# A change to a kernel

A Trainium2 kernel in raw Bass. Each change is traced through the code before it is run; then its result is given, and at the end why.

## The inputs

The reference program's inputs, by name, type and shape:

~~~text
x: float32 [8, 256, 512]
ctx_2048: float32 [8, 256, 512]
mask_BxS2_ff1: float32 [8, 256]
L0_xattn_Wq: float32 [512, 512]
L0_xattn_bq: float32 [512]
L0_xattn_Wk: float32 [512, 512]
L0_xattn_bk: float32 [512]
L0_xattn_Wv: float32 [512, 512]
L0_xattn_bv: float32 [512]
L0_xattn_Wqf: float32 [64, 32]
L0_xattn_Wkf: float32 [64, 32]
L0_xattn_Wo: float32 [512, 512]
L0_xattn_bo: float32 [512]
L0_ffn_w_gate: float32 [2048, 512]
L0_ffn_w_up: float32 [2048, 512]
L0_ffn_w_down: float32 [512, 2048]
L0_ffn_subln_weight: float32 [2048]
~~~

## The kernel

This version passes the check below. Parts that the changes do not touch are left out, as marked.

~~~python
from contextlib import ExitStack
from itertools import groupby
import numpy as np
import concourse.bass as bass
from concourse import mybir
from concourse.alu_op_type import AluOpType as ALU
ACT = mybir.ActivationFunctionType
F32 = mybir.dt.float32
F32R = mybir.dt.float32r
BF16 = mybir.dt.bfloat16
AX_X = mybir.AxisListType.X
P = 128
NB = 8
T = 256
H = 512
KC = H // P
NP = 8
FI = 2048
HF = FI // 2
VW = 66
VP = 68
NT = NB * T // P
WARM = 13
TERNARY_AFTER = ((2, "keys"), (3, "values"), (5, "kv"))
Y_ON_DVE = (0, 1, 2, 3, 4, 6, 8, 10, 11, 15, 16, 17, 18, 19, 21, 22, 23, 24, 26, 28, 30)
YK_ON_DVE = (1, 3, 4, 5, 6, 8, 10, 11, 12, 14, 15, 16, 17, 18, 19, 20, 22, 23, 25, 26, 28, 30)
YB_ON_ACT = (1, 3, 9, 13, 16, 17, 18, 19, 20, 21, 22, 25, 27, 28, 29)
HIGH_BANKS = (27, 29, 31)
HALVED = (14, 15)
FLOW = (
    "X0@6 V0.4 X1@7 V4.8 V8.12 L1 V12.18 W0.0@6 W0.1@7 Q0@0123 V18.24 A0@0123 K7 P6 F7 X2@5 S0@4 P7 X3@4 S1@5 W1.0@6 W1.1@7",
    "G0.0 Q1 U0.0 A1 G0.1 U0.1 G1.0 S2 U1.0 L2 X4 X5 G1.1 U1.1 W2.0 W2.1 S3 G2.0",
    "U2.0 Q2 G2.1 U2.1 L3 D0 A2 G3.0 U3.0 D1 X6 G3.1 U3.1 X7 S4 S5 W3.0 D2@3 W3.1",
    "G4.0 L4 U4.0 Q3 G4.1 U4.1 A3 G5.0 U5.0 X8 G5.1 D3 X9 S6 U5.1 S7 W4.1 D4@3 W4.0",
    "G6.0 Q4 U6.0 G6.1 A4 U6.1 D5 G7.0 U7.0 L5 X10 S8 X11 G7.1 U7.1 S9 W5.1 D6 L6",
    "W5.0 G8.0 Q5 U8.0 A5 G8.1 U8.1 D7 G9.0 X12 U9.0 G9.1 S10 X13 U9.1 S11 W6.0 D8@1 W6.1",
    "G10.0 Q6 L7 U10.0 A6 G10.1 U10.1 X14 X15 G11.0 S12 U11.0 W7.0 G11.1 S13 U11.1 W7.1",
    "G12.0 U12.0 Q7 D9@1 A7 G12.1 U12.1 D10 S14 S15 G13.0 U13.0 G13.1 U13.1 G14.0 U14.0 G14.1 U14.1 G15.0 U15.0 G15.1 U15.1 D11@3 D12 D13@0 D14@1 D15@45",
)
MAGIC = 12582912.0
COST = {
    "pe": {"kT#.#.#.#": 0.1135, "v#.#.#.#": 0.2285, "kf#.#.#.#": 0.027, "kv#.#.#.#": 0.06, "qT#.#.#.#": 0.117, "qf#.#.#.#": 0.0535,
           "pr#.#.#": 0.229, "at#.#.#.#.#": 0.055, "G#.#": 0.2157, "G#.#.#.#": 0.2157, "U#.#": 0.2157, "U#.#.#.#": 0.2157, "D#.#": 0.2157,
           "xT#.#": 0.109},
    "act": {
        "R#": 0.91, "RR#": 0.96, "Wk.hi#": 0.54, "Wo.hi#": 0.96, "Wq.hi#": 0.96, "Wv.hi#": 0.54, "ctx#.hi#": 0.95,
        "kT#.#.all": 0.36,  "kv#.#": 0.2, "oT#.#.hi": 0.49, "dy#.#": 0.49, "dr#.#": 0.49,
        "qT#.#.all": 0.36, "qf#.#.rows": 0.48, "w#.#.abs": 1.91, "w#.#.fma": 1.99, "xT#.hi": 0.48, "xq#.m": 0.71,
        "yk#": 1.15, "zz#": 1.05,
    },
    "dve": {
        "Wk.lo#": 0.61, "Wo.lo#": 1.16, "Wq.lo#": 1.14, "Wv.lo#": 0.67, "Y#": 1.13, "Z#": 1.14, "am#": 0.6, "ctx#.lo#": 1.13,
        "dt#.#": 0.62, "du#.#": 0.62, "kf#.#.rows": 0.65,
        "ln#.#.agg": 0.09, "ln#.#.bst": 0.6, "oT#.#.lo": 0.6, "on#.#": 0.6, "sx#": 0.12,
        "sy#": 0.08, "v#.#.rows": 0.61, "w#.#.min": 1.14, "w#.#.tern": 0.6, "w#.mean": 0.06, "w#.scale": 0.14, "w#.sum": 0.07, "x#.#": 0.6,
        "xT#.lo": 0.6, "xm#": 0.46, "xn#": 0.46, "xq#.b": 0.33, "y#": 0.66, "y#.#": 0.39, "yb#": 0.6, "yk#": 0.72, "ym#": 1.13,
        "zeros": 0.24,
    },
    "pool": {
        "CW": 0.25, "Y#": 2.33, "c#": 0.22, "cc#": 0.1, "cm#": 0.03, "crs#": 0.18, "kk#": 0.1, "kvh#": 1.5, "kvl#": 1.52,
        "ln#.#.rstd": 0.53, "ln#.#.var": 0.1, "mx#": 0.29, "ones": 0.09, "rs#": 0.47, "so#": 0.16, "ss#": 0.11, "sx#": 0.25, "sxi#": 0.2,
# ... lines 62 to 64 left out
LAND = {"xqT#": 2.5, "yqT#": 4.3, "yqT#.#": 3.2}
SLACK = 0.1
URGENT = {}
HOLDS = ("Y", "xbo")
HELD = ("kk", "xn", "xm", "yb", "yk")
def kind(name):
    return "".join("#" if d else "".join(g) for d, g in groupby(name, str.isdigit))
class Plan:
    def __init__(self):
        self.steps = []
        self.index = {}
    def add(self, lane, name, cost, waits, fn, dma=None):
        waits = [w for w in waits if w]
        assert name not in self.index, name
        self.index[name] = len(self.steps)
        self.steps.append((lane, name, cost, waits, fn, dma))
        return name
    def queues(self):
# ... lines 83 to 87 left out
        for i, (lane, _, _, waits, _, _) in enumerate(self.steps):
# ... lines 89 to 93 left out
        busy = [COST.get(s[0], {}).get(kind(s[1]), s[2]) for s in self.steps]
        late = [0.2 if s[0] == "pe" else 0.17 for s in self.steps]
        need = [1e9] * n
        t = 0.0
        for i in lanes["pe"]:
            need[i] = t
            t += busy[i]
        level = [i for i in range(n) if not missing[i]]
        before = list(missing)
# ... lines 103 to 114 left out
        free = {lane: 1.9 if lane == "act" else 0.0 for lane in lanes}
# ... lines 116 to 118 left out
        for _ in range(n):
# ... lines 120 to 142 left out
            if dma is None:
                free[lane] = t + busy[i]
                end = t + busy[i] + late[i]
                if lane == "pool" and name.startswith(HOLDS):
                    held = (t, t + busy[i])
            elif kind(name) in LAND:
                free[lane] = t + 0.47
                end = t + LAND[kind(name)]
            else:
                free[lane] = t + 0.47
                moved = max(moved, t + 1.0) + cost
                end = moved + 1.1
            for u in users[i]:
                missing[u] -= 1
                due[u] = max(due[u], end - (0.08 if self.steps[u][0] == lane != "pe" and dma is None else 0.0))
                if not missing[u] and self.steps[u][0] != "pe":
                    open_[self.steps[u][0]].append(u)
        return out
    def emit(self, nc, block, sems, dma_sems):
        order = self.queues()
        wanted = {w for s in self.steps for w in s[3]}
        at = {}
        for lane, q in order.items():
            count = 0
            for i in q:
                _, name, _, _, _, dma = self.steps[i]
                if dma is None:
                    if name in wanted:
                        count += 1
                        at[name] = (sems[lane], count)
        issued = {}
        for lane, q in order.items():
            for i in q:
                _, name, _, _, _, dma = self.steps[i]
                if dma is not None:
                    issued[dma] = issued.get(dma, 0) + 16
                    at[name] = (dma_sems[dma], issued[dma])
        def run(lane, eng):
            seen = {}
            for i in order.get(lane, []):
                _, name, _, waits, fn, dma = self.steps[i]
                need = {}
                for w in waits:
                    s, v = at[w]
                    if need.get(s, (0, None))[0] < v:
                        need[s] = (v, w)
                for s, (v, _) in need.items():
                    if seen.get(s, 0) < v:
                        eng.wait_ge(s, v)
                        seen[s] = v
                last = fn(eng)
                if dma is not None:
                    last.then_inc(dma_sems[dma], 16)
                elif name in at:
                    last.then_inc(sems[lane], 1)
        block.tensor(lambda e: run("pe", e))
        block.scalar(lambda e: run("act", e))
        block.vector(lambda e: run("dve", e))
        block.gpsimd(lambda e: run("pool", e))
        def sync(e):
            run("sp", e)
            e.wait_ge(dma_sems["out"], issued["out"])
        block.sync(sync)
def xattn_bitffn_kernel(nc, x_d, ctx_d, wk_d, wv_d, wq_d, wo_d, feat_d, small_d, bv_d, bo_d, g_d, wg_d, wu_d, wd_d, out_d):
    pl = Plan()
    add = pl.add
    dma_names = ["xqT0", "xqT1", "xqT2", "yqT0", "yqT1", "yqT2", "yqT3"] + [f"yqH{i}.{hh}" for i in HALVED for hh in range(2)]
    with ExitStack() as es:
        def sb(name, shape, dt):
            return es.enter_context(nc.sbuf_tensor(name, shape, dt))
        ps = es.enter_context(nc.psum_tensor("ps", [P, 8, 512], F32))
        small = sb("small", [P, 152], F32)
        eye, bq, bk, mask = small[:, 0:128], small[:, 128:132], small[:, 132:136], small[:, 136:152]
        kvc = sb("kvc", [P, NB, NP, 33], F32)
        cm = sb("cm", [P, 4], F32)
        wsum = sb("wsum", [P, 12], F32)
        wst = sb("wst", [P, 16], F32)
        st = sb("st", [P, 2, NT, 6], F32)
        mv = sb("mv", [P, 2, NT, 2], F32)
        lnv = sb("lnv", [P, 2, NT], F32)
        rstd = sb("rstd", [P, 2, NT], F32)
        tk = sb("tk", [P, 18, NT], F32)
        AM, SXI, SX, SX3, CC, C2, S0, S1, SS, VE, RS, CRS, M0, M1, MX, SYI, SO, KK = range(18)
        sy = sb("sy", [P, NT], F32)
        es.enter_context(nc.sbuf_tensor("pad352", [P, 88], F32, side="right"))
        fkr = es.enter_context(nc.sbuf_tensor("fkr", [P, 384], F32, side="right"))
        with ExitStack() as queries:
            wqh = queries.enter_context(nc.sbuf_tensor("wqh", [P, KC, H], F32R, side="right"))
            wql = queries.enter_context(nc.sbuf_tensor("wql", [P, KC, H], F32R, side="right"))
        yqTq = es.enter_context(nc.sbuf_tensor("yqTq", [P, 16, P], BF16, side="right"))
        es.enter_context(nc.sbuf_tensor("kept", [P, 3072], F32, side="right"))
        woh = sb("woh", [P, KC, H], F32R)
        wol = sb("wol", [P, KC, H], F32R)
        with ExitStack() as keys_place:
            kT = keys_place.enter_context(nc.sbuf_tensor("kT", [P, 1024], F32))
        qoh = sb("qoh", [P, 1024], F32R)
        qol = sb("qol", [P, 1024], F32R)
        tern = [sb(n, [P, 4 * FI], BF16) for n in ("tg", "tu", "td")]
        g_b = sb("g_b", [P, FI], F32)
        bo_b = sb("bo_b", [P, H], F32)
        xs = sb("xs", [P, NT, H], F32)
        xn = sb("xn", [P, 2, H], F32)
        top = es.enter_context(ExitStack())
        with ExitStack() as upper:
            kT_last = upper.enter_context(nc.sbuf_tensor("kT_last", [P, 1024], F32))
            qT = upper.enter_context(nc.sbuf_tensor("qT", [P, 1024], F32))
            upper.enter_context(nc.sbuf_tensor("low1", [P, 1024], F32))
            rows_of = upper.enter_context(nc.sbuf_tensor("rows_of", [P, 2, H], F32))
        aph = top.enter_context(nc.sbuf_tensor("aph", [P, 2048], F32R))
        apl = top.enter_context(nc.sbuf_tensor("apl", [P, 2048], F32R))
        with ExitStack() as early:
            def sbk(name, shape, dt):
                return early.enter_context(nc.sbuf_tensor(name, shape, dt))
# ... lines 256 to 262 left out
        def sbt(name, shape, dt):
            return top.enter_context(nc.sbuf_tensor(name, shape, dt))
        qf = sbt("qf", [P, 2048], F32)
        rb = sbt("rb", [P, HF], F32)
        zb = sbt("zb", [P, 3, HF], F32)
        xq32 = sbt("xq32", [P, H], F32)
        xqb = sbt("xqb", [P, H], BF16)
        xqT = sbt("xqT", [P, 3, KC, P], BF16)
        yqb = sbt("yqb", [P, FI], BF16)
        yqT2 = sbt("yqT", [P, 2, 16, P], BF16)
        top.close()
        yqTe = sb("yqTe", [P, 2, 16, P], BF16)
        rbe = sb("rbe", [P, HF], F32)
        zbe = sb("zbe", [P, HF], F32)
        LATE = NT - 3
        zuser = {}
        for u in range(2 * NT):
            zuser[u] = u % 3 if u < 2 * NT - 6 else {26: 2, 27: 3, 28: 0, 29: 1, 30: 2, 31: 3}[u]
        def zbuf(u):
            z = zuser[u]
            before = [w for w in range(u) if zuser[w] == z]
            return zbe[:, :] if z == 3 else zb[:, z, :], before[-1] if before else None
        def yqT(i):
            return yqTq[:, :, :] if i == NT - 1 else yqTe[:, i - LATE, :, :] if i in (LATE, LATE + 1) else yqT2[:, i % 2, :, :]
        def f32(ap):
            return ap.bitcast(F32)
        def dma(name, mb, waits, out, in_, sem):
            if sem not in dma_names:
                dma_names.append(sem)
            return add("sp", name, 2.9 * mb, waits, lambda e: e.dma_start(out, in_), sem)
        def mm(name, cost, waits, out, lhsT, rhs, start, stop):
            return add("pe", name, cost, waits, lambda e: e.matmul(out, lhsT, rhs, start=start, stop=stop))
        def act(name, cost, waits, out, in_, func, **kw):
            return add("act", name, cost, waits, lambda e: e.activation(out, in_, func, **kw))
        def tt(lane, name, cost, waits, out, a, b, op):
            return add(lane, name, cost, waits, lambda e: e.tensor_tensor(out, a, b, op))
        def ts(lane, name, cost, waits, out, a, s1, s2, op0, op1):
            return add(lane, name, cost, waits, lambda e: e.tensor_scalar(out, a, s1, s2, op0, op1))
        def stt(name, cost, waits, out, a, s, b, op0, op1):
            return add("dve", name, cost, waits, lambda e: e.scalar_tensor_tensor(out, a, s, b, op0, op1))
        def recip(name, cost, waits, out, a):
            return add("dve", name, cost, waits, lambda e: e.reciprocal(out, a))
        def products(tag, cost, waits, out, left, right, first=True, last=True):
            (lh, ll), (rh, rl) = left, right
            mm(tag + ".0", cost, waits, out, lh, rh, first, False)
            mm(tag + ".1", cost, [], out, lh, rl, False, False)
            return mm(tag + ".2", cost, [], out, ll, rh, False, last)
        add("pool", "cm0", 0.05, [], lambda e: e.memset(cm[:, 0:1], MAGIC))
        add("pool", "cm2", 0.05, [], lambda e: e.memset(cm[:, 2:3], -MAGIC))
        add("pool", "cm3", 0.05, [], lambda e: e.memset(cm[:, 3:4], 1e-8))
        add("pool", "cm1", 0.05, [], lambda e: e.memset(cm[:, 1:2], -0.5))
        act("table", 0.2, ["cm3"], wst[:, 13:14], cm[:, 3:4], ACT.Abs_reciprocal_sqrt)
        add("pool", "ones", 0.2, [], lambda e: e.memset(vt[:, :, :, :].rearrange("p a b (c d) -> p a b c d", c=2)[:, :, :, :, 32:34], 1.0))
        slot = [xs[:, 4 * s:4 * s + 4, :].rearrange("p a b -> p (a b)") for s in range(4)]
        slot_user = [[], [], [], []]
        def load_slot(name, s, src):
            return dma(name, 1.0, slot_user[s], slot[s], src, f"slot{s}")
        def split(tag, s, n, hi, lo, loads, war=()):
            w = FI // n
            slot_user[s] = []
            for h in range(n):
                c = slice(w * h, w * h + w)
                waits = [loads[h % len(loads)], *war]
                hh = act(f"{tag}.hi{h}", 0.06 + w * 8.7e-4, waits, hi[:, c], slot[s][:, c], ACT.Copy)
                slot_user[s].append(tt("dve", f"{tag}.lo{h}", 0.07 + w * 1.04e-3, [hh] + waits, lo[:, c], slot[s][:, c], f32(hi[:, c]), ALU.subtract))
            return slot_user[s]
        def flat(t):
            return t[:, :, :].rearrange("p a b -> p (a b)")
        bank_user = {b: [] for b in range(8)}
        listed = []
        open_banks = set()
        turn = [0]
        end1 = f"kv{NB - 1}.7.1.1"
        def ctx_load(b, n=1):
            w = KC * T // n
            for h in range(n):
                c = slice(w * h, w * h + w)
                dma(f"ctx{b}.in{h}", 0.5 / n, ctx_lo[b - 2] if b > 1 else [], craw[:, b % 2, c], ctx_d[b][:, c], f"ctx{b % 2}.{h}")
        def ctx_split(b, n=1):
            war = [f"v{b - 2}.1.3.2"] if b > 1 else []
            w = KC * T // n
            ctx_lo[b] = []
            for h in range(n):
                o = slice(w * h, w * h + w)
                c = slice(1024 * (b % 2) + w * h, 1024 * (b % 2) + w * h + w)
                act(f"ctx{b}.hi{h}", 0.06 + w * 8.7e-4, [f"ctx{b}.in{h}"] + war, aph[:, c], craw[:, b % 2, o], ACT.Copy)
                ctx_lo[b].append(tt("dve", f"ctx{b}.lo{h}", 0.07 + w * 1.04e-3, [f"ctx{b}.in{h}", f"ctx{b}.hi{h}"] + war, apl[:, c], craw[:, b % 2, o], f32(aph[:, c]), ALU.subtract))
        ctx_lo = {}
        cw = [slice(H * c, H * c + H) for c in range(KC)]
        def load_piece(c):
            dma(f"Wk.in{c}", 0.25, [], slot[0][:, cw[c]], wk_d[:, cw[c]], f"Wk{c}")
        def load_values(c):
            dma(f"Wv.in{c}", 0.25, [], slot[1][:, cw[c]], wv_d[:, cw[c]], f"Wv{c}")
        ctx_load(0, 4)
        for c in range(KC):
            load_piece(c)
        dma("small", 0.1, [], small[:, :], small_d, "small")
        dma("feat", 0.2, [], fkr[:, :], feat_d[:, 0:384], "feat")
        for c in range(KC):
# ... lines 362 to 368 left out
        Wq_lo = split("Wq", 2, 2, flat(wqh), flat(wql), ["Wq"])
        dma("g", 1.0, [], g_b[:, :], g_d, "g")
        raw_d = [wg_d, wu_d, wd_d]
        chunk_slot = [3, 0, 1, 2]
        def ternary_load(w):
            for c in range(4):
                s = chunk_slot[c]
                ld = load_slot(f"w{w}.{c}", s, raw_d[w][:, c * 2048:c * 2048 + 2048])
                act(f"w{w}.{c}.abs", 1.85, [ld], tern[w][:, c * 2048:c * 2048 + 2048], slot[s], ACT.Abs, accum_out=wsum[:, 4 * w + c:4 * w + c + 1])
        def ternary(w, b):
            q = 4 * w
            add("dve", f"w{w}.sum", 0.07, [f"w{w}.{c}.abs" for c in range(4)],
                lambda e: e.tensor_reduce(wst[:, q:q + 1], wsum[:, q:q + 4], AX_X, ALU.add))
            total = ps[:, b, 511:512]
            mm(f"w{w}.all", 0.25, [f"w{w}.sum", "ones"] + bank_user[b], total, wst[:, q:q + 1].broadcast_to((P, P)), vt[:, 0, 0, 32:33], True, True)
            bank_user[b] = [ts("dve", f"w{w}.mean", 0.1, [f"w{w}.all"], wst[:, q + 2:q + 3], total, 1.0 / (FI * H), 1e-5, ALU.mult, ALU.max)]
            recip(f"w{w}.scale", 0.07, [f"w{w}.mean"], wst[:, q + 3:q + 4], wst[:, q + 2:q + 3])
            for c in range(4):
# ... lines 387 to 392 left out
        def means(b, stage):
            if (b, stage) in TERNARY_AFTER:
                w = TERNARY_AFTER.index((b, stage))
                ternary(w, {"keys": 4, "kv": 2, "values": 6}[stage])
                if w < 2:
                    ternary_load(w + 1)
                else:
                    ts("pool", "CW", 0.3, ["w0.mean", "w1.mean"], CW, Mg, Mg, Mu, ALU.mult, ALU.mult)
                    load_slot("Wo", 3, wo_d)
                    for n in range(6):
                        dma(f"x{n}", 0.5, slot_user[n // 2], xs[:, 2 * n:2 * n + 2, :], x_d[n], f"x{n}")
                    ln1(0)
        Mg, Mu, Md = wst[:, 2:3], wst[:, 6:7], wst[:, 10:11]
        CW = wst[:, 12:13]
        def kT_of(b):
            return kT_last if b == NB - 1 else kT
        def qT_of(a):
            return qT if a else xn[:, :, :].rearrange("p t c -> p (t c)")
        def keys(b):
# ... lines 412 to 422 left out
            for oq, kc in order:
                waits = [ctx_lo[b][kc * len(ctx_lo[b]) // KC], Wk_lo[kc]]
                if kc == 0 and oq % 2 == 0:
                    waits += bank_user[banks[oq]]
                ws = slice(P * oq, P * oq + P)
                cs = slice(c0 + T * kc, c0 + T * kc + T)
# ... lines 429 to 432 left out
        def values(b, t):
# ... lines 434 to 436 left out
            for kc in range(KC):
                cs = slice(c0 + T * kc + P * t, c0 + T * kc + P * t + P)
                for z in range(3):
                    def call(kc=kc, cs=cs, z=z):
                        waits = [Wv_lo[kc]] + ctx_lo[b] + (bank_user[4 + t] if kc == z == 0 else [])
                        left, right = apl if z == 2 else aph, wol if z == 1 else woh
                        last = kc == KC - 1 and z == 2
                        (open_banks.remove if last else open_banks.add)(4 + t)
                        k = mm(f"v{b}.{t}.{kc}.{z}", 0.23, waits, out, left[:, cs], right[:, kc, :], kc == z == 0, last)
                        if last:
                            dst = vt[:, (2 * b + t) % 4, :, :].rearrange("p a (c d) -> p a c d", c=2)[:, :, :, 0:32]
                            src = out.rearrange("p (a c d) -> p a c d", a=NP, c=2)
                            bvv = bv_b[:, :].rearrange("p (a c d) -> p a c d", a=NP, c=2)
                            bank_user[4 + t] = [tt("dve", f"v{b}.{t}.rows", 0.62, [k, "bv", "ones"], dst, src, bvv, ALU.add)]
                    calls.append(call)
            return calls
        def features(b):
            for t in range(2):
                i = 2 * b + t
                for q in range(4):
                    for r in range(4):
                        for c in range(2):
                            waits = [f"kT{b}.{q}.all", "feat"] + (bank_user[r] if t == q == c == 0 else [])
                            o = T * q + P * t + 64 * c
                            left, right = kT_of(b)[32 * r:32 * r + 32, o:o + 64], fkr[32 * r:32 * r + 32, 64 * r:64 * r + 64]
                            out = ps[64 * c:64 * c + 64, r, 256 * t + 64 * q:256 * t + 64 * q + 64]
                            add("pe", f"kf{i}.{q}.{r}.{c}", 0.015, waits, lambda e, out=out, left=left, right=right, at=(32 * r, 64 * c): e.matmul(out, left, right, start=True, stop=True, tile_position=at))
            for r in range(4):
                dst = kp[:, :, 256 * r:256 * r + 256]
# ... lines 466 to 468 left out
                bank_user[r] = [stt(f"kf{b}.{r}.rows", 0.65, ready, dst, src, 0.0, on, ALU.max, ALU.mult)]
        def head(pr, hd):
            return 8 * (pr // 4) + 4 * hd + pr % 4
        def kv(b):
            calls = []
            base = 6 if b == NB - 1 else 0
            for half in range(2):
                for pr in range(4 * half, 4 * half + 4):
                    for t in range(2):
                        for c in range(2):
                            def call(half=half, pr=pr, t=t, c=c):
                                i = 2 * b + t
                                waits = [f"kf{b}.{r}.rows" for r in range(4)] + [f"v{b}.{t}.rows"] + (bank_user[base + half] if pr % 4 == t == c == 0 else [])
                                h = head(pr, c)
                                o = 256 * (h % 4) + 64 * (h // 4)
                                out = ps[64 * c:64 * c + 64, base + half, 33 * (pr % 4):33 * (pr % 4) + 33]
                                left, right = kp[:, t, o:o + 64], vt[:, i % 4, h // 2, 34 * (h % 2):34 * (h % 2) + 33]
                                k = add("pe", f"kv{b}.{pr}.{t}.{c}", 0.06, waits, lambda e: e.matmul(out, left, right, start=t == 0, stop=t == 1, tile_position=(0, 64 * c)))
                                if pr % 4 == 3 and t == 1 and c == 1:
                                    src = ps[:, base + half, 0:132].rearrange("p (c d) -> p c d", c=4)
                                    bank_user[base + half] = [act(f"kv{b}.{half}", 0.3, [f"kv{b}.{pr}.1.{z}" for z in range(2)], kvc[:, b, 4 * half:4 * half + 4, :], src, ACT.Copy)]
                            calls.append(call)
            return calls
        def bank():
            if listed:
                b = listed.pop(0)
            else:
                b = 4 + turn[0] % 4
                turn[0] += 1
            assert b not in open_banks
            return b
        def ln_stats(w, i, ready):
            add("dve", f"ln{w}.{i}.bst", 0.61, ready, lambda e: e.bn_stats(st[:, w, i, :], xs[:, i, :]))
            add("dve", f"ln{w}.{i}.agg", 0.08, [f"ln{w}.{i}.bst"], lambda e: e.bn_aggr(mv[:, w, i, :], st[:, w, i, :]))
            ts("pool", f"ln{w}.{i}.var", 0.25, [f"ln{w}.{i}.agg"], lnv[:, w, i:i + 1], mv[:, w, i, 1:2], 1.0, 1e-5, ALU.mult, ALU.add)
            return tt("pool", f"ln{w}.{i}.rstd", 0.47, [f"ln{w}.{i}.var", "cm1"], rstd[:, w, i:i + 1], lnv[:, w, i:i + 1], cm[:, 1:2], ALU.pow)
        def ln1(a):
            for t in range(2):
                i = 2 * a + t
                r = ln_stats(0, i, [f"x{a}"])
                war = [f"xT{i - 2}.3"] + ([f"oT0.{t}.hi", f"oT0.{t}.lo"] if a == 1 else []) if a else [f"warm{WARM - 1}"]
                ts("dve", f"xn{i}", 0.34, [r, f"ln0.{i}.agg"] + war, xn[:, t, :], xs[:, i, :], mv[:, 0, i, 0:1], rstd[:, 0, i:i + 1], ALU.subtract, ALU.mult)
        def transposes(tag, rows, waits):
            b = bank()
            for kc in range(KC):
                out, src = ps[:, b, P * kc:P * kc + P], rows[:, P * kc:P * kc + P]
                add("pe", f"{tag}.{kc}", 0.11, (waits + bank_user[b] + ["small"]) if kc == 0 else [], lambda e, out=out, src=src: e.transpose(out, src, eye))
            return b, f"{tag}.3"
        def s1(a, t):
            i = 2 * a + t
            b, k = transposes(f"xT{i}", xn[:, t, :], [f"xn{i}"])
            src = ps[:, b, :].rearrange("p (a c) -> p a c", a=KC)
            def cols(z):
                return z[:, 0:1024].rearrange("p (a c) -> p a c", a=KC)[:, :, P * t:P * t + P]
            act(f"xT{i}.hi", 0.5, [k], cols(aph), src, ACT.Copy)
            bank_user[b] = [tt("dve", f"xT{i}.lo", 0.62, [k, f"xT{i}.hi"], cols(apl), src, f32(cols(aph)), ALU.subtract)]
        def s2(a, halves=range(2)):
            for o2 in halves:
                b = bank()
                for oq in (2 * o2, 2 * o2 + 1):
                    out = ps[:, b, 256 * (oq % 2):256 * (oq % 2) + 256]
                    ws = slice(P * oq, P * oq + P)
                    for kc in range(KC):
                        waits = []
                        if kc == 0:
                            waits = Wq_lo + [f"xT{2 * a}.lo", f"xT{2 * a + 1}.lo"] + (bank_user[b] if oq % 2 == 0 else [])
                        cs = slice(T * kc, T * kc + T)
                        k = products(f"qT{a}.{oq}.{kc}", 0.1077, waits, out, (wqh[:, kc, ws], wql[:, kc, ws]), (aph[:, cs], apl[:, cs]), kc == 0, kc == KC - 1)
                bank_user[b] = [act(f"qT{a}.{oq}.all", 0.4, [k, "small"], qT_of(a)[:, T * oq:T * oq + T], ps[:, b, 256 * (oq % 2):256 * (oq % 2) + 256], ACT.Identity, bias=bq[:, oq:oq + 1]) for oq in (2 * o2, 2 * o2 + 1)]
        def s3(a):
            banks = [bank() for r in range(4)]
            for q2 in range(2):
                for r in range(4):
                    for c in range(2):
# ... lines 543 to 545 left out
                        left, right = fkr[rows, weights:weights + 64], qT_of(a)[rows, T * q:T * q + T]
                        waits = [f"qT{a}.{q}.all", "feat"] + (bank_user[banks[r]] if q2 == c == 0 else [])
                        add("pe", f"qf{a}.{q2}.{r}.{c}", 0.0535, waits, lambda e, out=out, left=left, right=right, at=(32 * r, 64 * c): e.matmul(out, left, right, start=True, stop=True, tile_position=at))
            war = [f"at{a - 1}.1.1.{r}.{hd}" for r in range(4) for hd in range(2)] if a else ctx_lo[NB - 1]
            for r in range(4):
# ... lines 551 to 553 left out
        def s4(a):
            banks = [[bank() for hd in range(2)] for n in range(2)]
            for n in range(2):
                for q2 in range(2):
                    for r in range(4):
                        for hd in range(2):
                            pr, rows = 4 * q2 + r, slice(64 * hd, 64 * hd + 64)
                            waits = [f"qf{a}.{r}.rows"] if n == q2 == hd == 0 else []
                            if q2 == r == 0:
                                waits = waits + bank_user[banks[n][hd]] + [f"kv{a}.0", f"kv{a}.1"]
                            out = ps[32 * r:32 * r + 32, banks[n][hd], 256 * q2:256 * q2 + 256]
                            left = kvc[rows, a, pr, 0:32] if n else kvc[rows, a, pr, 32:33].broadcast_to((64, 32))
                            right = qf[rows, T * pr:T * pr + T]
                            add("pe", f"at{a}.{n}.{q2}.{r}.{hd}", 0.055, waits, lambda e, out=out, left=left, right=right, at=(64 * hd, 32 * r): e.matmul(out, left, right, start=True, stop=True, tile_position=at))
            for hd in range(2):
                den, num = ps[:, banks[0][hd], :], ps[:, banks[1][hd], :]
                dens, nums = [[f"at{a}.{n}.1.{r}.{hd}" for r in range(4)] for n in range(2)]
                inv = kT[:, 512 * hd:512 * hd + 512]
                part = (rows_of if a else xn)[:, hd, :]
                hi, lo = [z[:, 512 * hd:512 * hd + 512] for z in (qoh, qol)]
                act(f"dy{a}.{hd}", 0.5, dens + ["cm3"], inv, den, ACT.Abs_reciprocal_sqrt, bias=cm[:, 3:4])
                act(f"dr{a}.{hd}", 0.5, [f"dy{a}.{hd}"], inv, inv, ACT.Square)
                bank_user[banks[0][hd]] = [stt(f"dt{a}.{hd}", 0.62, dens + [f"dr{a}.{hd}"], part, den, 1e-8, inv, ALU.add, ALU.mult)]
                stt(f"du{a}.{hd}", 0.62, [f"dt{a}.{hd}"], part, part, 2.0, inv, ALU.subtract, ALU.mult)
                bank_user[banks[1][hd]] = [tt("dve", f"on{a}.{hd}", 0.62, nums + [f"du{a}.{hd}"], part, num, part, ALU.mult)]
                act(f"oT{a}.{hd}.hi", 0.5, [f"on{a}.{hd}", f"du{a}.{hd}"], hi, part, ACT.Copy, scale=-1.0)
                stt(f"oT{a}.{hd}.lo", 0.62, [f"oT{a}.{hd}.hi", f"on{a}.{hd}"], lo, part, -1.0, f32(hi), ALU.mult, ALU.subtract)
            for i in (2 * a, 2 * a + 1):
                tt("pool", f"xbo{i}", 1.23, [f"xn{i}", "bo"], xs[:, i, :], xs[:, i, :], bo_b[:, :], ALU.add)
        def col(k, i):
            return tk[:, k, i:i + 1]
        def s6(a, t):
            i = 2 * a + t
            b = bank()
            for kc in (0, 2, 1, 3):
                hd = kc % 2
                o = 512 * hd + T * (kc // 2) + P * t
                cs = slice(o, o + P)
                waits = ([f"oT{a}.{hd}.lo"] if kc < 2 else []) + (Wo_lo + bank_user[b] if kc == 0 else [])
                k = products(f"pr{i}.{kc}", 0.2138, waits, ps[:, b, :], (qoh[:, cs], qol[:, cs]), (woh[:, kc, :], wol[:, kc, :]), kc == 0, kc == KC - 1)
            bank_user[b] = [tt("dve", f"x1.{i}", 0.62, [k, f"xbo{i}"], xs[:, i, :], ps[:, b, :], xs[:, i, :], ALU.add)]
            r = ln_stats(1, i, [f"x1.{i}"])
            war = [f"xq{i - 1}.b"] if i else [end1]
            ts("dve", f"xm{i}", 0.34, [r, f"ln1.{i}.agg"] + war, xq32[:, :], xs[:, i, :], mv[:, 1, i, 0:1], rstd[:, 1, i:i + 1], ALU.subtract, ALU.mult)
            add("dve", f"am{i}", 0.61, [f"xm{i}"], lambda e: e.tensor_reduce(col(AM, i), xq32[:, :], AX_X, ALU.max, apply_absolute_value=True))
            ts("pool", f"sxi{i}", 0.3, [f"am{i}"], col(SXI, i), col(AM, i), 1e-5, 1.0 / 127.0, ALU.max, ALU.mult)
            recip(f"sx{i}", 0.07, [f"sxi{i}"], col(SX, i), col(SXI, i))
            act(f"xq{i}.m", 0.7, [f"sx{i}", f"am{i}", f"xm{i}", "cm0"], xq32[:, :], xq32[:, :], ACT.Identity, scale=col(SX, i), bias=cm[:, 0:1])
            war = [f"xqT{i - 1}"] if i else [end1]
            add("dve", f"xq{i}.b", 0.34, [f"xq{i}.m"] + war, lambda e: e.tensor_scalar(xqb[:, :], xq32[:, :], MAGIC, None, ALU.subtract))
            war = [f"U{i - 3}.1"] if i > 2 else [end1]
            add("sp", f"xqT{i}", 0.4, [f"xq{i}.b"] + war, lambda e: e.dma_start_transpose(xqT[:, i % 3, :, :], xqb[:, :]), f"xqT{i % 3}")
            ts("pool", f"sx3{i}", 0.35, [f"sxi{i}"], col(SX3, i), col(SXI, i), col(SXI, i), col(SXI, i), ALU.mult, ALU.mult)
            tt("pool", f"cc{i}", 0.15, [f"sx3{i}", "CW"], col(CC, i), col(SX3, i), CW, ALU.mult)
            ts("pool", f"c2{i}", 0.25, [f"cc{i}"], col(C2, i), col(CC, i), col(CC, i), 1.0 / FI, ALU.mult, ALU.mult)
        def gate_up(i, h):
            calls = []
            base = 4 if 2 * i + h in HIGH_BANKS else 0
            for w, nm, b0 in ((0, "G", base), (1, "U", base + 2)):
                for kc in range(KC):
                    for n in range(2):
                        def call(w=w, nm=nm, b0=b0, kc=kc, n=n):
                            waits = []
                            if kc == 0 and n == 0:
                                waits = bank_user[b0] + bank_user[b0 + 1] + [f"xqT{i}"] + [f"w{w}.{c}.tern" for c in range(4)]
                            o = FI * kc + HF * h + 512 * n
                            last = kc == KC - 1 and n == 1
                            name = f"{nm}{i}.{h}" if last else f"{nm}{i}.{h}.{kc}.{n}"
                            mm(name, 0.2138, waits, ps[:, b0 + n, :], xqT[:, i % 3, kc, :], tern[w][:, o:o + 512], kc == 0, kc == KC - 1)
                            if last:
                                gate_rows() if nm == "G" else up_rows()
                        calls.append(call)
            u = 2 * i + h
            zs, z_before = zbuf(u)
            two = u >= 2 * NT - 6
            r_ = rbe if two and u % 2 else rb
            r_war = f"qT{NB - 1}.3.3.2" if u == 2 * NT - 5 else f"zz{u - (2 if u > 2 * NT - 6 else 1)}" if u else end1
            def gate_rows():
                g = ps[:, base:base + 2, :].rearrange("p a b -> p (a b)")
                act(f"R{u}", 0.95, [f"G{i}.{h}", r_war], r_[:, :], g, ACT.Relu)
                bank_user[base] = bank_user[base + 1] = [f"R{u}"]
                act(f"RR{u}", 0.97, [f"R{u}"], r_[:, :], r_[:, :], ACT.Square)
            def up_rows():
                war = [f"yb{z_before}"] if z_before is not None else [end1] + [f"oT{NB - 1}.{hd}.{z}" for hd in range(2) for z in ("hi", "lo")] if u == 27 else [end1]
                bank_user[base + 2] = bank_user[base + 3] = [tt("dve", f"Z{u}", 1.15, [f"U{i}.{h}", f"RR{u}"] + war, zs, ps[:, base + 2:base + 4, :].rearrange("p a b -> p (a b)"), r_[:, :], ALU.mult)]
                quick = u in Y_ON_DVE
                act(f"zz{u}", 1.07, [f"Z{u}"], r_[:, :], zs, ACT.Square, accum_out=col(S0 + h, i))
                tt("dve" if quick else "pool", f"Y{u}", 1.15 if quick else 2.3, [f"Z{u}", f"zz{u}", "g"], zs, zs, g_b[:, HF * h:HF * h + HF], ALU.mult)
                add("dve", f"ym{u}", 1.15, [f"Y{u}"], lambda e: e.tensor_reduce(col(M0 + h, i), zs, AX_X, ALU.max, apply_absolute_value=True))
                if h:
                    quantize()
            def quantize():
                tt("pool", f"ss{i}", 0.15, [f"zz{u - 1}", f"zz{u}"], col(SS, i), col(S0, i), col(S1, i), ALU.add)
                ts("pool", f"ve{i}", 0.25, [f"ss{i}", f"c2{i}"], col(VE, i), col(SS, i), col(C2, i), 1e-6, ALU.mult, ALU.add)
                tt("pool", f"rs{i}", 0.47, [f"ve{i}", "cm1"], col(RS, i), col(VE, i), cm[:, 1:2], ALU.pow)
                tt("pool", f"crs{i}", 0.15, [f"rs{i}", f"cc{i}"], col(CRS, i), col(RS, i), col(CC, i), ALU.mult)
                ts("pool", f"mx{i}", 0.35, [f"ym{u - 1}", f"ym{u}", f"crs{i}"], col(MX, i), col(M0, i), col(M1, i), col(CRS, i), ALU.max, ALU.mult)
                ts("pool", f"syi{i}", 0.3, [f"mx{i}"], col(SYI, i), col(MX, i), 1e-5, 1.0 / 127.0, ALU.max, ALU.mult)
                recip(f"sy{i}", 0.07, [f"syi{i}"], sy[:, i:i + 1], col(SYI, i))
                tt("dve" if i >= NT - 3 else "pool", f"kk{i}", 0.1, [f"sy{i}", f"crs{i}"], col(KK, i), sy[:, i:i + 1], col(CRS, i), ALU.mult)
                tt("pool", f"so{i}", 0.15, [f"syi{i}", "w2.mean"], col(SO, i), col(SYI, i), Md, ALU.mult)
                for hh in range(2):
                    v = 2 * i + hh
                    z = zbuf(v)[0]
                    ready = [f"kk{i}", f"ym{v}", f"Y{v}", "cm0"]
                    if v in YK_ON_DVE:
                        ts("dve", f"yk{v}", 0.72, ready, z, z, col(KK, i), cm[:, 0:1], ALU.mult, ALU.add)
                    else:
                        act(f"yk{v}", 1.13, ready, z, z, ACT.Identity, scale=col(KK, i), bias=cm[:, 0:1])
                    war = [f"yqT{i - 1}.{hh}" if i - 1 in HALVED else f"yqT{i - 1}"] if i else [end1]
                    dst = yqb[:, HF * hh:HF * hh + HF]
                    if v in YB_ON_ACT:
                        act(f"yb{v}", 1.0, [f"yk{v}", "cm2"] + war, dst, z, ACT.Identity, bias=cm[:, 2:3])
                    else:
                        add("dve", f"yb{v}", 0.6, [f"yk{v}"] + war, lambda e, dst=dst, z=z: e.tensor_scalar(dst, z, MAGIC, None, ALU.subtract))
                war = [f"qT{NB - 1}.3.3.2"] if i == NT - 1 else [f"qT{NB - 1}.3.3.2" if i == LATE else f"qf{NB - 1}.1.3.1"] if i in (LATE, LATE + 1) else [f"D{i - 2}.15"] if i > 1 else [end1]
                if i in HALVED:
                    for hh in range(2):
                        add("sp", f"yqT{i}.{hh}", 0.9, [f"yb{2 * i + hh}"] + war,
                            lambda e, hh=hh: e.dma_start_transpose(yqT(i)[:, 8 * hh:8 * hh + 8, :], yqb[:, HF * hh:HF * hh + HF]), f"yqH{i}.{hh}")
                else:
                    add("sp", f"yqT{i}", 1.8, [f"yb{2 * i}", f"yb{2 * i + 1}"] + war, lambda e: e.dma_start_transpose(yqT(i), yqb[:, :]), f"yqT{i % 4}")
            return calls
        def down(i):
            calls = []
            cell = {}
            n = 2 if i == NT - 1 else 1
            w = H // n
            for j, c in [(j, c) for js in (range(0, 8), range(8, 16)) for c in range(n) for j in js]:
                def call(j=j, c=c):
                    waits = []
                    if j == 0:
                        cell[c] = bank()
                        open_banks.add(cell[c])
                        waits = [f"yqT{i}.0" if i in HALVED else f"yqT{i}"] + [f"w2.{z}.tern" for z in range(4)] + bank_user[cell[c]]
                    if j == 8 and i in HALVED:
                        waits = [f"yqT{i}.1"]
                    b = cell[c]
                    k = mm(f"D{i}.{j}" if c == n - 1 else f"D{i}.{j}.{c}", 0.2138 / n, waits, ps[:, b, 0:w], yqT(i)[:, j, :], tern[2][:, 512 * j + w * c:512 * j + w * c + w], j == 0, j == 15)
                    if j == 15:
                        open_banks.remove(b)
                        cs = slice(w * c, w * c + w)
                        tag = f"{i}" if n == 1 else f"{i}.{c}"
                        bank_user[b] = [stt(f"y{tag}", 0.7 / n, [k, f"so{i}", f"ln1.{i}.bst", f"xm{i}"], xs[:, i, cs], ps[:, b, 0:w], col(SO, i), xs[:, i, cs], ALU.mult, ALU.add)]
                        dma(f"out{tag}", 0.25 / n, [f"y{tag}"], out_d[i // 2, :, i % 2, cs], xs[:, i, cs], "out")
                calls.append(call)
            return calls
        def run_all(calls):
            for call in calls:
                call()
        zeros = xn[:, 0, 0:320].bitcast(BF16)
        add("dve", "zeros", 0.3, [], lambda e: e.memset(xn[:, 0, 0:320], 0.0))
        for n in range(WARM):
            mm(f"warm{n}", 0.427, ["zeros"], ps[:, 7, :], zeros[:, 0:128], zeros[:, 128:640], True, True)
        ternary_load(0)
        last = NB - 1
        for b in range(last):
            keys(b)
            means(b, "keys")
            if b >= 1:
                ctx_load(b + 1)
            else:
                ctx_split(1)
            run_all(values(b, 0))
            if b:
                run_all(kv(b - 1))
            means(b, "kv")
# ... lines 721 to 728 left out
        for word in " ".join(FLOW).split():
            word, _, banks = word.partition("@")
            listed += [int(z) for z in banks]
            c, (n, _, m) = word[0], word[1:].partition(".")
            n = int(n)
            if c == "V":
                run_all(last_values[n:int(m)])
                if int(m) == len(last_values):
                    dma("bo", 0.25, [f"v{last}.0.rows", f"v{last}.1.rows"], bo_b[:, :], bo_d, "bo")
                    Wo_lo += split("Wo", 3, 2, flat(woh), flat(wol), ["Wo"], [f"v{last}.1.3.2"])
                    for b in range(6, NB):
                        dma(f"x{b}", 0.5, slot_user[b // 2], xs[:, 2 * b:2 * b + 2, :], x_d[b], f"x{b}")
            elif c == "K":
# ... lines 742 to 766 left out
        sems = {lane: es.enter_context(nc.semaphore(f"s_{lane}")) for lane in ("pe", "act", "dve", "pool", "sp")}
        dma_sems = {n: es.enter_context(nc.semaphore(f"q_{n}")) for n in dma_names}
        with nc.Block() as block:
            pl.emit(nc, block, sems, dma_sems)
_INS = ["x", "ctx", "wk", "wv", "wq", "wo", "feat", "small", "bv", "bo", "g", "wg", "wu", "wd"]
def kernel(**inputs):
# ... lines 773 to 777 left out
    def rows(w, k):
        return w.T.reshape(k, P, -1).transpose(1, 0, 2).reshape(P, -1)
    def wide(v):
        return _np.broadcast_to(v, (P, v.size))
    def cols(v):
        return v.reshape(-1, P).T
# ... lines 784 to 788 left out
    small = _np.concatenate([_np.eye(P, dtype=_np.float32), cols(a["L0_xattn_bq"]), cols(a["L0_xattn_bk"]), cols(a["mask_BxS2_ff1"].reshape(-1))], 1)
# ... lines 790 to 800 left out
    for name in _INS:
        v = _np.ascontiguousarray(laid[name])
        arrays[f"in_{name}_dram"] = v
        args.append(nc.dram_tensor(f"in_{name}_dram", v.shape, _mybir.dt.from_np(v.dtype), kind="ExternalInput").ap())
    args.append(nc.dram_tensor("out_0_dram", (NB, P, 2, H), _mybir.dt.float32, kind="ExternalOutput").ap())
# ... lines 806 to 809 left out
~~~

## The check

Each version is built for the chip and then run in the instruction-level simulator with its race detector on. The run must end, and the outputs must be finite and agree with the reference within bounds. A version can fail by a data race, a semaphore race, a deadlock, NaN or inf, wrong values, a read of memory that it has not written, or a refusal by the build. The simulator fills memory that was never written with NaN and refuses most reads of bytes that still belong to an earlier tile. The race detector takes semaphore waits and drains, with what follows from them, as order. Queue order serves between TensorE's matmuls and transposes, except in the row-tile case below; on another engine it does not order a compute instruction's write after an earlier compute instruction's read, whatever the distance. It also counts as data races, when nothing orders them, two engines on one PSUM bank and 32-partition quadrant, reads included; two matmuls from different row tiles of one tiling mode into one bank and quadrant; and two Pool instructions in which different Q7 cores both read or both write the same 16 partitions, the cores being counted from each operand's start partition. A wait on an engine's compute instruction covers its earlier compute instructions. Most reads of SBUF or PSUM bytes last written under another tensor's name are refused, padding included.

## Change 1, to the kernel above

~~~diff
--- before.py
+++ after.py
@@ -26,7 +26,7 @@
 YK_ON_DVE = (1, 3, 4, 5, 6, 8, 10, 11, 12, 14, 15, 16, 17, 18, 19, 20, 22, 23, 25, 26, 28, 30)
 YB_ON_ACT = (1, 3, 9, 13, 16, 17, 18, 19, 20, 21, 22, 25, 27, 28, 29)
 HIGH_BANKS = (27, 29, 31)
-HALVED = (14, 15)
+HALVED = (14,)
 FLOW = (
     "X0@6 V0.4 X1@7 V4.8 V8.12 L1 V12.18 W0.0@6 W0.1@7 Q0@0123 V18.24 A0@0123 K7 P6 F7 X2@5 S0@4 P7 X3@4 S1@5 W1.0@6 W1.1@7",
     "G0.0 Q1 U0.0 A1 G0.1 U0.1 G1.0 S2 U1.0 L2 X4 X5 G1.1 U1.1 W2.0 W2.1 S3 G2.0",
@@ -214,6 +214,7 @@
         small = sb("small", [P, 152], F32)
         eye, bq, bk, mask = small[:, 0:128], small[:, 128:132], small[:, 132:136], small[:, 136:152]
         kvc = sb("kvc", [P, NB, NP, 33], F32)
+        eyeb = sb("eyeb", [P, P], BF16)
         cm = sb("cm", [P, 4], F32)
         wsum = sb("wsum", [P, 12], F32)
         wst = sb("wst", [P, 16], F32)
@@ -312,6 +313,7 @@
         add("pool", "cm3", 0.05, [], lambda e: e.memset(cm[:, 3:4], 1e-8))
         add("pool", "cm1", 0.05, [], lambda e: e.memset(cm[:, 1:2], -0.5))
         act("table", 0.2, ["cm3"], wst[:, 13:14], cm[:, 3:4], ACT.Abs_reciprocal_sqrt)
+        add("dve", "eyeb", 0.2, ["small"], lambda e: e.tensor_copy(eyeb[:, :], eye))
         add("pool", "ones", 0.2, [], lambda e: e.memset(vt[:, :, :, :].rearrange("p a b (c d) -> p a b c d", c=2)[:, :, :, :, 32:34], 1.0))
         slot = [xs[:, 4 * s:4 * s + 4, :].rearrange("p a b -> p (a b)") for s in range(4)]
         slot_user = [[], [], [], []]
@@ -637,9 +639,10 @@
                 war = [f"yb{z_before}"] if z_before is not None else [end1] + [f"oT{NB - 1}.{hd}.{z}" for hd in range(2) for z in ("hi", "lo")] if u == 27 else [end1]
                 bank_user[base + 2] = bank_user[base + 3] = [tt("dve", f"Z{u}", 1.15, [f"U{i}.{h}", f"RR{u}"] + war, zs, ps[:, base + 2:base + 4, :].rearrange("p a b -> p (a b)"), r_[:, :], ALU.mult)]
                 quick = u in Y_ON_DVE
-                act(f"zz{u}", 1.07, [f"Z{u}"], r_[:, :], zs, ACT.Square, accum_out=col(S0 + h, i))
-                tt("dve" if quick else "pool", f"Y{u}", 1.15 if quick else 2.3, [f"Z{u}", f"zz{u}", "g"], zs, zs, g_b[:, HF * h:HF * h + HF], ALU.mult)
-                add("dve", f"ym{u}", 1.15, [f"Y{u}"], lambda e: e.tensor_reduce(col(M0 + h, i), zs, AX_X, ALU.max, apply_absolute_value=True))
+                y, junk, free = (r_[:, :], qf[:, HF * h:HF * h + HF], [f"at{NB - 1}.1.1.{r}.{hd}" for r in range(4) for hd in range(2)]) if i == NT - 1 else (zs, r_[:, :], [f"zz{u}"])
+                act(f"zz{u}", 1.07, [f"Z{u}"] + (free if i == NT - 1 else []), junk, zs, ACT.Square, accum_out=col(S0 + h, i))
+                tt("dve" if quick else "pool", f"Y{u}", 1.15 if quick else 2.3, [f"Z{u}", "g"] + (free if i < NT - 1 else []), y, zs, g_b[:, HF * h:HF * h + HF], ALU.mult)
+                add("dve", f"ym{u}", 1.15, [f"Y{u}"], lambda e: e.tensor_reduce(col(M0 + h, i), y, AX_X, ALU.max, apply_absolute_value=True))
                 if h:
                     quantize()
             def quantize():
@@ -654,7 +657,7 @@
                 tt("pool", f"so{i}", 0.15, [f"syi{i}", "w2.mean"], col(SO, i), col(SYI, i), Md, ALU.mult)
                 for hh in range(2):
                     v = 2 * i + hh
-                    z = zbuf(v)[0]
+                    z = (rbe if hh else rb)[:, :] if i == NT - 1 else zbuf(v)[0]
                     ready = [f"kk{i}", f"ym{v}", f"Y{v}", "cm0"]
                     if v in YK_ON_DVE:
                         ts("dve", f"yk{v}", 0.72, ready, z, z, col(KK, i), cm[:, 0:1], ALU.mult, ALU.add)
@@ -667,6 +670,8 @@
                     else:
                         add("dve", f"yb{v}", 0.6, [f"yk{v}"] + war, lambda e, dst=dst, z=z: e.tensor_scalar(dst, z, MAGIC, None, ALU.subtract))
                 war = [f"qT{NB - 1}.3.3.2"] if i == NT - 1 else [f"qT{NB - 1}.3.3.2" if i == LATE else f"qf{NB - 1}.1.3.1"] if i in (LATE, LATE + 1) else [f"D{i - 2}.15"] if i > 1 else [end1]
+                if i == NT - 1:
+                    return
                 if i in HALVED:
                     for hh in range(2):
                         add("sp", f"yqT{i}.{hh}", 0.9, [f"yb{2 * i + hh}"] + war,
@@ -674,6 +679,20 @@
                 else:
                     add("sp", f"yqT{i}", 1.8, [f"yb{2 * i}", f"yb{2 * i + 1}"] + war, lambda e: e.dma_start_transpose(yqT(i), yqb[:, :]), f"yqT{i % 4}")
             return calls
+        def last_transposes(hh):
+            i, banks = NT - 1, (6, 7) if hh == 0 else (2, 3)
+            for j in range(8):
+                out = ps[:, banks[j // 4], :].bitcast(BF16)[:, P * (j % 4):P * (j % 4) + P]
+                o = HF * hh + P * j
+                waits = ([f"yb{2 * i + hh}", "eyeb"] if j == 0 else []) + (bank_user[banks[j // 4]] if j % 4 == 0 else [])
+                add("pe", f"yT{hh}.{j}", 0.065, waits, lambda e, o=o, out=out: e.transpose(out, yqb[:, o:o + P], eyeb[:, :]))
+            for z in range(2):
+                src = ps[:, banks[z], :].bitcast(BF16)[:, 0:512].rearrange("p (a c) -> p a c", a=4)
+                dst = yqT(i)[:, 8 * hh + 4 * z:8 * hh + 4 * z + 4, :]
+                if z:
+                    add("dve", f"yqT{i}.{hh}.{z}", 0.5, [f"yT{hh}.7"], lambda e, src=src, dst=dst: e.tensor_copy(dst, src))
+                else:
+                    act(f"yqT{i}.{hh}.{z}", 0.5, [f"yT{hh}.3"], dst, src, ACT.Copy)
         def down(i):
             calls = []
             cell = {}
@@ -682,12 +701,14 @@
             for j, c in [(j, c) for js in (range(0, 8), range(8, 16)) for c in range(n) for j in js]:
                 def call(j=j, c=c):
                     waits = []
+                    if i == NT - 1 and c == 0 and j % 8 == 0:
+                        last_transposes(j // 8)
                     if j == 0:
                         cell[c] = bank()
                         open_banks.add(cell[c])
-                        waits = [f"yqT{i}.0" if i in HALVED else f"yqT{i}"] + [f"w2.{z}.tern" for z in range(4)] + bank_user[cell[c]]
-                    if j == 8 and i in HALVED:
-                        waits = [f"yqT{i}.1"]
+                        waits = ([f"yqT{i}.0.{z}" for z in range(2)] if i == NT - 1 else [f"yqT{i}.0" if i in HALVED else f"yqT{i}"]) + [f"w2.{z}.tern" for z in range(4)] + bank_user[cell[c]]
+                    if j == 8:
+                        waits = [f"yqT{i}.1"] if i in HALVED else [f"yqT{i}.1.{z}" for z in range(2)] if i == NT - 1 else []
                     b = cell[c]
                     k = mm(f"D{i}.{j}" if c == n - 1 else f"D{i}.{j}.{c}", 0.2138 / n, waits, ps[:, b, 0:w], yqT(i)[:, j, :], tern[2][:, 512 * j + w * c:512 * j + w * c + w], j == 0, j == 15)
                     if j == 15:
~~~

### Trace

1. The diff in order.
- `HALVED` loses 15, so the semaphores `yqH15.0/1` vanish.
- New SBUF tensor `eyeb` [128,128] BF16, 256 bytes, on the left stack after `kvc`.
- New DVE step `eyeb` copies `eye` out of `small`.
- `up_rows` at i=15: `zz` dumps its elementwise output into `qf`, and `Y` and `ym` use `r_` (`rb`/`rbe`) instead of `zs`.
- `quantize` at i=15: `yk` and `yb` take `rb`/`rbe`, and the function returns before its DMA transpose.
- New `last_transposes(hh)`: eight PE transposes of `yqb` into banks (6,7) or (2,3), then an ACT copy and a DVE copy into `yqTq`.
- `down(15)` calls it at j=0 and j=8 for c=0 and waits on its copies.

2. Space. Is there room for 256 bytes? Left stack through `sy`: 608+8448+16+48+64+768+256+128+128+1152+64 = 11680. Adding `woh`/`wol` 16384, `qoh`/`qol` 8192, `tern` 49152, `g_b` 8192, `bo_b` 2048, `xs` 32768, `xn` 4096 and `aph`/`apl` 16384 gives 148896. The `sbt` group is 8192+4096+12288+2048+1024+3072+4096+8192 = 43008, making 191904. The right side is 352+1536+16384 = 18272, making 210176. The Trainium skill puts usable SBUF near 208 KiB, so about 2,650 bytes remain before the change and about 2,400 after, less a few bytes of padding. The `early` group is left out; from use, `craw` 8192, `kp` 8192, `vt` 8704 and a split `Wk` 16384 come to about 41472, below the `sbt` group's 43008. It appears to fit, though the unseen lines keep this from being exact.

3. Does the shift break an overlay? Every overlay on the left (`kT` under `qoh`; `upper`, `aph`/`apl` and `yqTe`/`rbe`/`zbe` at one base) moves by the same 256 bytes, a multiple of 32. The right-hand stack, `yqTq` over `wqh` included, does not move. Relations and alignment hold.

4. `eyeb`. The writer is the DVE `tensor_copy`, which waits `"small"`, the DMA that fills `eye`. The reader is `yT{hh}.0`; `"eyeb"` is in its wait list, and `yT{hh}.1` to `.7` follow on PE behind that wait. Written before the first read, under its own name.

5. `zz30` and `zz31` into `qf`. The columns are 0:1024 for h=0 and 1024:2048 for h=1, within [P,2048]. Who touched `qf` last? The `at7` matmuls read `right = qf[rows, ...]`. The wait list holds all eight `at7.1.1.{r}.{hd}`, last in `s4(7)`, and a wait on PE covers its earlier steps. Those reads themselves waited for the `qf7` rows. No other printed line writes `qf` after A7. The WAR is closed by `free`.

6. `Y` into `r_`. For u=30, `two` is true and u is even, so `r_` is `rb`; for u=31 it is `rbe`. `quantize` picks `rbe if hh else rb`, which matches. `Y` dropped its wait on `zz`: can a race follow? `zz` reads `zs` and writes `qf`; `Y` reads `zs` and `g_b` and writes `r_`. They share only reads of `zs`. The other users of `r_` are `R`, `RR` (writers on ACT) and `Z` (reader on DVE). `Z` waits `RR`, and `Y` waits `Z{u}`, which orders all three, including for `Y31` on Pool (31 is not in `Y_ON_DVE`). For `Y30`, on DVE itself, `emit` issues `wait_ge` on the engine's own semaphore, so program order alone is not relied on.

7. Earlier users of `r_`: `R30` still waits `zz28` and `R31` waits `zz29`, both ACT dumps into `rb`/`rbe` at i=14, where `junk` remains `r_`. Then `ym30` waits `Y30`; `yk30` waits `kk15`, `ym30` and `Y30` before overwriting `rb` in place; `yb30` waits `yk30`. The same chain serves 31, with `yk31` on ACT and `yb31` on DVE. Neither `zs` buffer has a later writer, so the unread remainder is harmless. The lambda for `ym` closes over `y`, local to each `up_rows` call, so no late binding occurs.

8. A middle trip, i=7: `y` is `zs`, `junk` is `r_`, and `free` is `[zz{u}]`, added to the waits of `Y`. The list equals the old one.

9. `yqb`. `yb30` waits `yqT14.0` and `yb31` waits `yqT14.1`, since 14 remains in `HALVED`; those DMA names still exist. Transposes at hh=0 wait `yb30`, and at hh=1 wait `yb31`. Both RAW and WAR are held.

10. Banks for hh=0. U31 has base 4, so it wrote banks 6 and 7, with `bank_user` `Z31`. D12 carries no bank and takes one of 4 to 7 by `turn`; if it took 6 or 7, the entry is `y12`. Either way j=0 waits `bank_user[6]` and j=4 waits `bank_user[7]`. D15 is listed on 4 and 5, so no open accumulation group is in 6 or 7. For hh=1, bank 2 holds `Z30` and bank 3 holds `y11` from `D11@3`; j=0 and j=4 wait those. D13 and D14 use 0 and 1. Could a transpose clear written-bits of D15? The skill confines the clearing to the bank written; banks 4 and 5 are not touched.

11. Reading the banks. ACT copies bank 6 after `yT0.3`, while PE may write bank 7: different banks. DVE copies bank 7 after `yT0.7`. The pairs in 2 and 3 go likewise. No two engines share a bank, and nothing after D15 reuses these.

12. Legality. Each transpose writes BF16 from BF16 input, 128 contiguous elements, starting at byte 0, 256, 512 or 768 of the bank. The Trainium skill says a transpose writes its input dtype, and lands correctly where pairs are aligned words at unit step, as here. ScalarE and VectorE may read PSUM in any dtype. The copies read 512 BF16, 1024 bytes, exactly the four written blocks. Integers within ±127 are exact in BF16.

13. Layout. Block j yields `yqT[p, j, t] = yqb[t, 128j+p]`, as `D` wants: hh=0 fills blocks 0-3 and 4-7, hh=1 fills 8-11 and 12-15.

14. `yqTq` lies over `wqh`. The DMA's `war` on `qT7.3.3.2` is gone with the early return. Does anything replace it? The copies wait `yT{hh}.3` or `yT{hh}.7`, later on PE than W7.1's matmuls, and a wait on PE covers its earlier instructions. Closed.

15. `down(15)`. For c=0, j=0, `last_transposes(0)` is added first, then `bank()` pops 4; c=1 pops 5. The j=0 waits hold `yqT15.0.0` and `.1`, covering blocks 0-7; the j=8 waits hold `yqT15.1.0` and `.1`. For D14, j=8 still waits `yqT14.1`; for D7 it is `[]`, as before. A cycle? `yT0.0` depends on `yb30`, which goes back through `kk15` to U15.1, earlier on PE; `yT1.0` depends on `yb31`, equally upstream and not on D15. No cycle. `queues` is partly left out; the new names fall back to their stated costs.

16. Weighing. No fault survives. The riskiest new access is the copy into `yqTq` without the old `war`; the wait `[f"yT{hh}.3"]`/`[f"yT{hh}.7"]` closes it through PE order. Second is `zz` into `qf`, closed by `free`. Remaining doubt lies in the unseen `early` allocations and `queues`. The forecast is a pass.

Verdict before the run: it passes the check (chance of passing: 88 in 100).

### Result

The version passed the check.

## Why change 1 passed

A near version failed with a data race:

~~~text
PsumBankConflict: PSUM bank conflict (core 0): Activation READ(ps) and the earlier DVE READ(ps) both use PSUM bank 6, partitions 0-31, and nothing orders them: the earlier instruction is DVE instruction #505 and engine Activation is only synchronized with DVE instructions through #501.
Prior Instruction I-5340 : DVE TensorCopy wait:S[s_pe]>=454 out=[dt.bfloat16@yqTq_set+512:[[2048, 128], [1, 512]]] in=[dt.bfloat16@ps_set+6656:[[8192, 128], [1, 512]]]  update:S[s_dve]++1
[cut]
~~~

From that version to this one:

~~~diff
--- before.py
+++ after.py
@@ -681,13 +681,17 @@
             return calls
         def last_transposes(hh):
-            i, b = NT - 1, 6 + hh
-            out = ps[:, b, :].bitcast(BF16)
+            i, banks = NT - 1, (6, 7) if hh == 0 else (2, 3)
             for j in range(8):
+                out = ps[:, banks[j // 4], :].bitcast(BF16)[:, P * (j % 4):P * (j % 4) + P]
                 o = HF * hh + P * j
-                waits = [f"yb{2 * i + hh}", "eyeb"] + bank_user[b] if j == 0 else []
-                add("pe", f"yT{hh}.{j}", 0.065, waits, lambda e, o=o, j=j: e.transpose(out[:, P * j:P * j + P], yqb[:, o:o + P], eyeb[:, :]))
-            src = out.rearrange("p (a c) -> p a c", a=8)
-            act(f"yqT{i}.{hh}.0", 0.5, [f"yT{hh}.7"], yqT(i)[:, 8 * hh:8 * hh + 4, :], src[:, 0:4, :], ACT.Copy)
-            add("dve", f"yqT{i}.{hh}.1", 0.5, [f"yT{hh}.7"], lambda e: e.tensor_copy(yqT(i)[:, 8 * hh + 4:8 * hh + 8, :], src[:, 4:8, :]))
+                waits = ([f"yb{2 * i + hh}", "eyeb"] if j == 0 else []) + (bank_user[banks[j // 4]] if j % 4 == 0 else [])
+                add("pe", f"yT{hh}.{j}", 0.065, waits, lambda e, o=o, out=out: e.transpose(out, yqb[:, o:o + P], eyeb[:, :]))
+            for z in range(2):
+                src = ps[:, banks[z], :].bitcast(BF16)[:, 0:512].rearrange("p (a c) -> p a c", a=4)
+                dst = yqT(i)[:, 8 * hh + 4 * z:8 * hh + 4 * z + 4, :]
+                if z:
+                    add("dve", f"yqT{i}.{hh}.{z}", 0.5, [f"yT{hh}.7"], lambda e, src=src, dst=dst: e.tensor_copy(dst, src))
+                else:
+                    act(f"yqT{i}.{hh}.{z}", 0.5, [f"yT{hh}.3"], dst, src, ACT.Copy)
         def down(i):
             calls = []
~~~

The easiest place to break is the evacuation of the eight transposes by two engines. `banks = (6, 7) if hh == 0 else (2, 3)` with `banks[j // 4]` puts four blocks in each bank. ACT then reads only `banks[0]`, after `yT{hh}.3`, and DVE reads only `banks[1]`, after `yT{hh}.7`.

The near version used `b = 6 + hh`, so all eight 256-byte blocks filled one 2 KiB bank. Both copies waited only on `yT{hh}.7`, and nothing ordered one after the other. The message names that pair. The DVE TensorCopy reads `ps_set+6656`, which in 1024-element banks is 6144 + 512: the second half of bank 6. ACT reads the same bank and is synchronized with DVE only through #501, not #505.

The deciding rule is that two engines on one PSUM bank and quadrant conflict, reads included, even at disjoint columns. The check states it, the message shows it, and the Trainium skill's PSUM page measured ScalarE-read against VectorE-read raising the error on trn2.

Before a bank is rewritten, `bank_user[banks[j // 4]] if j % 4 == 0` waits for each bank's last reader. The lost `war` on `yqTq` is covered because the copies wait for PE steps later than the last `wqh` read.

The trace in hindsight. The forecast was right. Step 11 decided it: "ACT copies bank 6 after `yT0.3`, while PE may write bank 7: different banks", backed by the per-bank waits in step 10. Step 16 ranks the lost `war` first, though the near run shows bank sharing was the sharper risk.

One small false step: 8, "The list equals the old one". The old order was `Z`, `zz`, `"g"`; now it is `Z`, `"g"`, `zz`. The same three names remain, and only the order of issued waits could change.

Step 2's sums recount correctly, but its 41472 for `early` rests on left-out lines, and steps 14 and 15 lean on the unprinted FLOW dispatch and `queues`. The pass settles space and build order. It settles nothing about a chip run.

To carry over. When PSUM evacuation is split between ScalarE and VectorE, check that the two copies read different banks (or quadrants) or that a wait orders them; disjoint columns of one bank do not suffice.
